# A change to a kernel

A Trainium2 kernel in raw Bass. Each change is traced through the code before it is run; then its result is given, and at the end why.

## The inputs

From the reference program:

~~~python
kernel_name = 'mk_metaformer_d4_conv_nchw256_r4_406051'
~~~

The reference program's inputs, by name, type and shape:

~~~text
x: float32 [8, 64, 16, 16]
L0_conv_Wq: float32 [64, 64]
L0_conv_bq: float32 [64]
L0_conv_Wk: float32 [64, 64]
L0_conv_bk: float32 [64]
L0_conv_Wv: float32 [128, 64]
L0_conv_bv: float32 [128]
L0_conv_Wf: float32 [64, 64]
L0_conv_bf: float32 [64]
L0_conv_bn_gamma: float32 [64]
L0_conv_bn_beta: float32 [64]
L0_conv_bn_mean: float32 [64]
L0_conv_bn_var: float32 [64]
L0_ffn_router_w: float32 [8, 64]
L0_ffn_w1: float32 [8, 64, 64]
L0_ffn_b1: float32 [8, 64]
L0_ffn_w2: float32 [8, 64, 64]
L0_ffn_b2: float32 [8, 64]
L1_conv_qkv_w: float32 [192, 64]
L1_conv_qkv_b: float32 [192]
L1_conv_fc_w: float32 [4, 4]
L1_conv_fc_b: float32 [4]
L1_conv_ln_g: float32 [16]
L1_conv_ln_b: float32 [16]
L1_conv_proj_w: float32 [64, 64]
L1_conv_proj_b: float32 [64]
L1_ffn_gate_w: float32 [64, 16]
L1_ffn_gate_b: float32 [16]
L1_ffn_w1: float32 [16, 64, 128]
L1_ffn_w2: float32 [16, 64, 128]
L1_ffn_w3: float32 [16, 128, 64]
L2_conv_phi_w: float32 [24, 256]
L2_conv_phi_b: float32 [24]
L2_conv_rms_w: float32 [256]
L2_conv_alpha_pre: float32 [1]
L2_conv_alpha_post: float32 [1]
L2_conv_alpha_res: float32 [1]
L2_conv_conv_w: float32 [64, 64, 3, 3]
L2_conv_conv_b: float32 [64]
L2_ffn_router_w: float32 [8, 64]
L2_ffn_w1: float32 [8, 64, 64]
L2_ffn_b1: float32 [8, 64]
L2_ffn_w2: float32 [8, 64, 64]
L2_ffn_b2: float32 [8, 64]
L3_conv_codebook: float32 [256, 64]
L3_ffn_gate_w: float32 [64, 8]
L3_ffn_gate_b: float32 [8]
L3_ffn_W1: float32 [8, 64, 128]
L3_ffn_b1: float32 [8, 128]
L3_ffn_W2: float32 [8, 128, 64]
L3_ffn_b2: float32 [8, 64]
~~~

## The kernel

This version passes the check below. Parts that the changes do not touch are left out, as marked.

~~~python
import concourse.bass as bass
from concourse import mybir
from contextlib import ExitStack
B, C, H, W = 8, 64, 16, 16
P = 128
NT = B * H * W // P
HALF = NT // 2
NPIX = H * W
DILS = (1, 2, 4, 8)
PADX = 8
CODES = 256
EPS_C, EPS_T = 1e-6, 1e-5
MOE = [dict(E=8, D2=64, act="gelu", skip=True, norm=True, swiglu=False),
       dict(E=16, D2=128, act="silu", skip=False, norm=True, swiglu=True),
       dict(E=8, D2=64, act="gelu", skip=True, norm=True, swiglu=False),
       dict(E=8, D2=128, act="gelu", skip=False, norm=False, swiglu=False)]
PACKS = {
    "x": [("xT", P, NT * C)],
    "c0": [("wqkv", P, 256), ("bqkv", P, 256), ("ident", P, P), ("headmask", P, 128),
           ("headmean", P, P), ("blockmask", P, 16), ("wf", P, 64), ("bf", P, 64), ("bng", P, 64), ("bnb", P, 64),
           ("bnm", P, 64), ("bnv", P, 64)],
    "c1": [("xR", P, NT * C)],
# ... lines 23 to 34 left out
STAGED = ("m0", "m1", "m2", "m3")
WSCALE = 64.0
CSCALE = 16.0
SPREAD = [0, 2]
DIRECT = [1, 3]
SPLIT = [("c0", "wqkv"), ("r", "rw0"), ("m0", "w1_0"), ("m0", "w2_0"), ("l1", "qkvw"), ("r", "rw1"), ("m1", "w1_1"),
         ("m1", "wu_1"), ("m1", "w2_1"), ("l2", "convw"), ("r", "rw2"), ("m2", "w1_2"), ("m2", "w2_2"), ("l2", "cbT"),
         ("r", "rw3"), ("m3", "w1_3"), ("m3", "w2_3")]
SPLIT_COLS = 512
PACK_OF = {name: pk for pk, name in SPLIT}
HIGHS = ["wqkv", "w1_1", "wu_1", "w2_1", "rw0", "w1_0", "w2_0", "qkvw", "rw1", "rw2", "w1_2", "w2_2", "rw3", "w1_3",
         "convw", "cbT", "w2_3"]
POOL_LOWS = ["wqkv", "w1_1", "wu_1", "convw", "cbT", "w2_3"]
VEC_LOWS = [name for name in HIGHS if name not in POOL_LOWS]
HALF_PACK = [("identh", P, P), ("rowshift", P, 3 * P), ("sel0", 16, 4 * P), ("sel3", 16, 8 * P)]
def pack_columns(spec):
    at, where = 0, {}
    for name, rows, cols in spec:
        where[name] = (at, rows, cols)
        at += cols
    return where, at
def metaformer(nc: bass.Bass, dram, codebook, out):
    fp32, fp16, i32, u32 = mybir.dt.float32, mybir.dt.float16, mybir.dt.int32, mybir.dt.uint32
    ALU = mybir.AluOpType
    ACT = mybir.ActivationFunctionType
    AX = mybir.AxisListType.X
    ctx = ExitStack()
    with ctx:
        def sb(name, shape, dt=fp32):
            return ctx.enter_context(nc.sbuf_tensor(name, shape, dt))
        def sem(name):
            return ctx.enter_context(nc.semaphore(name))
        packs, K = {}, {}
        kvx_mem = sb("kvx_mem", [P, 3 * (NT + 2 * PADX) * 2 * C])
        staged_at = NT * 256
        for pk, spec in PACKS.items():
            where, width = pack_columns(spec)
            if pk in STAGED:
                packs[pk] = kvx_mem[:, staged_at:staged_at + width]
                staged_at += width
            else:
                packs[pk] = sb("pack_" + pk, [P, width])[:, :]
            for name, (at, rows, cols) in where.items():
# ... lines 78 to 82 left out
        WH, WL = {}, {}
        for _, name in SPLIT + [("", "mix"), ("", "projs")]:
            cols = K[name].shape[1] if name in K else 64
            WH[name] = sb(name + "_high", [P, cols], fp16)[:, :]
            WL[name] = sb(name + "_low", [P, cols], fp16)[:, :]
# ... lines 88 to 160 left out
        DEPTH = 8
        HIGH_LAG, LOW_LAG, LAG, PLAIN_LAG = 2, 3, 5, 3
        ring = DEPTH * 512
        g = kvx_mem[:, 0:ring].rearrange("p (a c) -> p a c", a=DEPTH)
        gw = kvx_mem[:, ring:2 * ring].rearrange("p (a c) -> p a c", a=DEPTH)
        gh = kvx_mem[:, 2 * ring:5 * ring // 2].bitcast(fp16).rearrange("p (a c) -> p a c", a=DEPTH)
        gl = kvx_mem[:, 5 * ring // 2:3 * ring].bitcast(fp16).rearrange("p (a c) -> p a c", a=DEPTH)
        b2low = sb("b2low", [16, 65])
        b2both = sb("b2both", [16, 64], fp16)
        bank = [ctx.enter_context(nc.psum_tensor(f"bank{i}", [P, 512], fp32)) for i in range(8)]
        loaded = {pk: sem("loaded_" + pk) for pk in packs}
        S = {n: sem(n) for n in (
            "vec_step src_ready high_ready low_ready halves_T chan_act chan_vec weight_scaled weight_high weight_low_pool weight_low_vec "
            "consts_set qkv_out qkv_in sq_ready qk_normed q_T q_chan kv_out kv_sq "
            "norm_begun kvn_out heads_ready gate_out gmax_ready gexp_ready gated wf_in wf_out "
            "logits_out sub_ready exp_ready comb_ready comb_T comb_act comb_vec b2_ready "
            "h_out act_out cb_out weighted out_added routed b2_both base_ready unit_high unit_low_vec unit_low_pool second_out acc_in "
            "logit_product logit_summed value_product tap_row_summed kv1_out kv1_in shift_out shift_in att_sub att_exp mix_set mix_out pb_out pbias_in "
            "cent_ready fsq_ready proj_out "
            "pads_set stack_T stack_act xsum_ready pool_out phis_ready poolT_in co_out cz_ready "
            "ce_ready post_ready bias_added conv_out conv_scaled conv_added cb_sq norm_out norm_set z_squared zz_ready dot_out nd_ready max_ready idx_ready gathered0 gathered1 gathered2 gathered3 stored").split()}
        block = ctx.enter_context(nc.Block())
        chunks = 4
        SPL = ["ln0", "ln1", "ln2", "stk", "fln", "ln3", "ln4", "ln5", "ln6", "ln7"]
        TRN = [x for x in SPL if x != "ln4"]
        units = [m["E"] * m["D2"] // P for m in MOE]
        first_unit = [chunks * sum(units[:m]) for m in range(4)]
        def spreads(m):
            return chunks * sum(units[a] for a in SPREAD if a < m)
        def added_before(m):
            return chunks * sum(units[a] for a in DIRECT if a < m)
        def low_on_pool(m, k):
            return MOE[m]["swiglu"] or k % 2 == 1
        def lows(m, k, pool):
            before = sum(low_on_pool(a, b) == pool for a in range(m) for b in range(chunks * units[a]))
            return before + sum(low_on_pool(m, b) == pool for b in range(k + 1))
        AFTER_MOE = ("ln2", "ln4", "ln6")
        LOGIT_ORDER = [(r, i) for r in (1, 0, 2) for i in range(4)]
        SUMMED_BY_TENSOR = 0
        SHIFTS = [(i, r) for r in (0, 2) for i in range(4)]
        slots = [big[:, 768 * n:768 * n + 768] for n in range(6)] + \
                [pool_prod[:, 768 * n:768 * n + 768] for n in range(3)]
        logit_slots = [slots[4 + n % 4] for n in range(4)] + slots[0:4] + [slots[4 + n % 4] for n in range(4)]
        def taps(r, i, a, c0, c1):
            first = kvx[:, r, PADX - DILS[i]:PADX - DILS[i] + NT, a, c0:c1]
            (part, parts), (tile, tiles), (one, cols) = first.ap
            return bass.AP(first.tensor, first.offset,
                           [[part, parts], [DILS[i] * tile, 3], [tile, tiles], [one, cols]])
        @block.sync
        def _(sp):
            for pk in ("x", "r", "m1", "l2", "m3"):
                sp.dma_start(packs[pk], dram[pk]).then_inc(loaded[pk], 16)
            for c in range(chunks):
                sp.wait_ge(S["out_added"], added_before(3) + units[3] * (c + 1))
                t = slice(4 * c, 4 * c + 4)
                sp.dma_start(out[:, t, :], res[:, t, :]).then_inc(S["stored"], 16)
            sp.wait_ge(S["stored"], 16 * chunks)
        @block.gpsimd
        def _(pool):
            def scale_weights(names):
                for name in names:
                    pool.wait_ge(loaded[PACK_OF[name]], 16)
                    nc.gpsimd.tensor_scalar(K[name], K[name], WSCALE, 1.0, ALU.mult, ALU.mult)\
                        .then_inc(S["weight_scaled"], 1)
            def weight_lows(names):
                for name in names:
                    pool.wait_ge(S["weight_high"], HIGHS.index(name) + 1)
                    cols = K[name].shape[1]
                    for at in range(0, cols, SPLIT_COLS):
                        part = slice(at, min(at + SPLIT_COLS, cols))
                        last = nc.gpsimd.tensor_tensor(WL[name][:, part], K[name][:, part], WH[name][:, part],
                                                       ALU.subtract)
                    last.then_inc(S["weight_low_pool"], 1)
            nc.gpsimd.memset(zrow[:, :], 0.0).then_inc(S["consts_set"], 1)
            nc.gpsimd.memset(probe[:, :], 0.0).then_inc(S["consts_set"], 1)
            nc.gpsimd.memset(minus[:, :], -WSCALE / 2).then_inc(S["consts_set"], 1)
            scale_weights(["wqkv"])
            weight_lows(["wqkv"])
            scale_weights(["w1_1", "wu_1"])
            weight_lows(["w1_1", "wu_1"])
            scale_weights(["convw", "cbT", "w2_3"])
            pool.wait_ge(S["gexp_ready"], 4)
            weight_lows(["convw", "cbT", "w2_3"])
            def with_skip(m):
                pool.wait_ge(S["src_ready"], chunks * (SPL.index(f"ln{2 * m + 1}") + 1))
                nc.gpsimd.tensor_tensor(base[:, :, :], res[:, :, :], xn[:, :, :], ALU.add).then_inc(S["base_ready"], 1)
            def unit_lows(m):
                for k in range(chunks * units[m]):
                    if low_on_pool(m, k):
                        n = first_unit[m] + k
                        pool.wait_ge(S["unit_high"], n + 1)
                        nc.gpsimd.tensor_tensor(gl[:, n % DEPTH, :], gw[:, n % DEPTH, :], gh[:, n % DEPTH, :],
                                                ALU.subtract).then_inc(S["unit_low_pool"], 1)
            def plain_lows():
                pool.wait_ge(S["routed"], 1)
                for k in range(chunks * units[3]):
                    if low_on_pool(3, k):
                        n = first_unit[3] + k
                        pool.wait_ge(S["unit_high"], n + 1)
                        nc.gpsimd.tensor_tensor(gl[:, n % DEPTH, :], g[:, n % DEPTH, :], gh[:, n % DEPTH, :],
                                                ALU.subtract).then_inc(S["unit_low_pool"], 1)
            with_skip(0)
            unit_lows(0)
            pool.wait_ge(S["second_out"], chunks * units[0])
            for x in (0, PADX + NT):
                nc.gpsimd.memset(kvx[:, :, x:x + PADX, :, :].rearrange("p r x a c -> p r (x a c)"), 0.0)\
                    .then_inc(S["pads_set"], 1)
            unit_lows(1)
            nc.gpsimd.tensor_tensor(cb2, K["cbT"], K["cbT"], ALU.mult).then_inc(S["cb_sq"], 1)
            pool.wait_ge(S["post_ready"], 1)
            nc.gpsimd.tensor_tensor(base[:, :, :], res[:, :, :],
                                    cbs[:, :].unsqueeze(1).broadcast_to([P, NT, C]), ALU.add)\
                .then_inc(S["bias_added"], 1)
            pool.wait_ge(S["bias_added"], 1)
            pool.wait_ge(S["conv_scaled"], 2)
            nc.gpsimd.tensor_tensor(base[:, :, :], base[:, :, :], fx[:, :, :], ALU.add).then_inc(S["conv_added"], 1)
            with_skip(2)
            unit_lows(2)
            for x in range(NT):
                pool.wait_ge(S["idx_ready"], x + 1)
                nc.gpsimd.indirect_dma_start(
                    out=zq[:, x, :], out_offset=None, in_=codebook,
                    in_offset=bass.IndirectOffsetOnAxis(ap=ix8[:, x, 0:1], axis=0))\
                    .then_inc(S[f"gathered{x // 4}"], 16)
            plain_lows()
        @block.scalar
        def _(act):
            for pk in ("c0", "half", "c1", "m0", "l1", "m2"):
                act.dma_start(packs[pk], dram[pk]).then_inc(loaded[pk], 16)
            def high(name, c, src=xn):
                act.wait_ge(S["src_ready"], chunks * SPL.index(name) + c + 1)
                nc.scalar.activation(xt[:, 4 * c:4 * c + 4, 0, :], src[:, 4 * c:4 * c + 4, :], ACT.Copy)\
                    .then_inc(S["high_ready"], 1)
            def split(name, between=None):
                src = {"stk": stk, "fln": fx}.get(name, xn)
                for c in range(2 if name in AFTER_MOE else 0, chunks):
                    high(name, c, src)
                if between:
                    between()
                if name in TRN:
                    act.wait_ge(S["halves_T"], 2 * TRN.index(name) + 1)
                    nc.scalar.activation(xs[:, 0:1024], bank[6][:, :].bitcast(fp16), ACT.Copy)\
                        .then_inc(S["chan_act"], 1)
            def load_table(function):
                act.wait_ge(S["consts_set"], 2)
                nc.scalar.activation(probe[:, 1:2], probe[:, 0:1], function)
            def moe(m):
                cfg = MOE[m]
                E = cfg["E"]
                for h in range(2):
                    act.wait_ge(S["sub_ready"], 2 * m + h + 1)
                    t = slice(HALF * h, HALF * h + HALF)
                    nc.scalar.activation(rp[:, t, 0:E], rl[:, t, 0:E], ACT.Exp).then_inc(S["exp_ready"], 1)
                load_table(ACT.Silu if cfg["swiglu"] else ACT.Gelu)
                if m in SPREAD:
                    act.wait_ge(S["comb_T"], 2 * SPREAD.index(m) + 1)
                    nc.scalar.activation(cT[0:2 * E, 0:1024], bank[4][0:2 * E, :].bitcast(fp16), ACT.Copy)\
                        .then_inc(S["comb_act"], 1)
                N = chunks * units[m]
                if m == 3:
                    for k in range(N):
                        n = first_unit[m] + k
                        act.wait_ge(S["h_out"], n + 1)
                        if n >= DEPTH:
                            act.wait_ge(S["second_out"], n - DEPTH + 1)
                        for dst, done in ((g, "act_out"), (gh, "unit_high")):
                            nc.scalar.activation(dst[:, n % DEPTH, :], bank[k % 4][:, :], ACT.Gelu,
                                                 bias=K["b1_3"][:, k % units[m]:k % units[m] + 1],
                                                 scale=1 / WSCALE).then_inc(S[done], 1)
                    return
                for k in range(N + LAG + 1):
                    n = first_unit[m] + k
                    if k == N + 3:
                        high(f"ln{2 * m + 2}", 0)
                        high(f"ln{2 * m + 2}", 1)
                    if k < N:
                        act.wait_ge(S["h_out"], n + 1)
                        if n >= DEPTH:
                            act.wait_ge(S["second_out"], n - DEPTH + 1)
                        if cfg["swiglu"]:
                            nc.scalar.activation(g[:, n % DEPTH, :], bank[k % 2][:, :], ACT.Silu, scale=1 / WSCALE)\
                                .then_inc(S["act_out"], 1)
                        else:
                            nc.scalar.activation(g[:, n % DEPTH, :], bank[k % 4][:, :], ACT.Gelu,
                                                 bias=K[f"b1_{m}"][:, k % units[m]:k % units[m] + 1],
                                                 scale=1 / WSCALE).then_inc(S["act_out"], 1)
                    if HIGH_LAG <= k < N + HIGH_LAG:
                        n -= HIGH_LAG
                        act.wait_ge(S["weighted"], n + 1)
                        nc.scalar.activation(gh[:, n % DEPTH, :], gw[:, n % DEPTH, :], ACT.Copy)\
                            .then_inc(S["unit_high"], 1)
            def weight_high(name):
                if name in POOL_LOWS:
                    act.wait_ge(S["weight_scaled"], POOL_LOWS.index(name) + 1)
                else:
                    act.wait_ge(loaded[PACK_OF[name]], 16)
                nc.scalar.activation(WH[name], K[name], ACT.Copy, scale=1.0 if name in POOL_LOWS else WSCALE)\
                    .then_inc(S["weight_high"], 1)
            def square(n):
                act.wait_ge(S["qkv_in"], n + 1)
                nc.scalar.activation(big[:, 256 * n:256 * n + 256].rearrange("p (t c) -> p t c", c=P),
                                     qkv[:, 2 * n:2 * n + 2, 0:P], ACT.Square).then_inc(S["sq_ready"], 1)
# ... lines 363 to 423 left out
            def squares(h):
                nc.scalar.activation(fq[:, 8 * h:8 * h + 8, :], xn[:, 8 * h:8 * h + 8, :], ACT.Square)\
                    .then_inc(S["z_squared"], 1)
# ... lines 427 to 438 left out
        def _(dve):
            V = nc.vector
            steps = [0]
            def seq(ins):
                steps[0] += 1
                ins.then_inc(S["vec_step"], 1)
                dve.wait_ge(S["vec_step"], steps[0])
            def bc(ap, n):
                return ap.unsqueeze(len(ap.shape)).broadcast_to(list(ap.shape) + [n])
            def row(ap, n):
                return ap.unsqueeze(1).broadcast_to([ap.shape[0], n] + list(ap.shape[1:]))
            def rsqrt(dst, src, n):
                bits = seed[:, 0:n]
                seq(V.tensor_scalar(bits, src.bitcast(i32), 1, None, ALU.arith_shift_right))
                seq(V.tensor_scalar(dst.bitcast(i32), bits, -1.0, float(0x5F1FFFF9), ALU.mult, ALU.add))
                tmp, part = bits.bitcast(fp32), step_part[:, 0:n]
                seq(V.scalar_tensor_tensor(tmp, dst, -0.703952253, dst, ALU.mult, ALU.mult))
                seq(V.tensor_tensor(tmp, tmp, src, ALU.mult))
                seq(V.scalar_tensor_tensor(dst, tmp, 1.68191391, dst, ALU.add, ALU.mult))
                V.scalar_tensor_tensor(tmp, dst, -1.0, dst, ALU.mult, ALU.mult)
                seq(V.tensor_scalar_mul(part, dst, 3.0 / 8))
                seq(V.tensor_tensor(tmp, tmp, src, ALU.mult))
                seq(V.scalar_tensor_tensor(tmp, tmp, 10.0 / 3, tmp, ALU.add, ALU.mult))
                seq(V.scalar_tensor_tensor(dst, tmp, 5.0, part, ALU.add, ALU.mult))
            def low(name, c, src=xn):
                t = slice(4 * c, 4 * c + 4)
                dve.wait_ge(S["high_ready"], chunks * SPL.index(name) + c + 1)
                V.tensor_tensor(xt[:, t, 1, :], src[:, t, :], xt[:, t, 0, :], ALU.subtract)\
                    .then_inc(S["low_ready"], 1)
            def split(name):
                src = {"stk": stk, "fln": fx}.get(name, xn)
                for c in range(2 if name in AFTER_MOE else 0, chunks):
                    low(name, c, src)
                if name in TRN:
                    dve.wait_ge(S["halves_T"], 2 * TRN.index(name) + 2)
                    V.tensor_copy(xs[:, 1024:2048], bank[7][:, :].bitcast(fp16)).then_inc(S["chan_vec"], 1)
            def stats(src, x0, x1, eps, signal=False):
                for x in range(x0, x1):
                    last = V.bn_stats(bst[:, x, :], src[:, x, :])
                    if x == x0 and signal:
                        last.then_inc(S["norm_begun"], 1)
                seq(last)
# ... lines 481 to 488 left out
            def normed(src, x0, x1):
                seq(V.tensor_tensor(xn[:, x0:x1, :], src[:, x0:x1, :], bc(mean[:, x0:x1], C), ALU.subtract))
                for x in range(x0, x1, 4):
                    V.tensor_tensor(xn[:, x:x + 4, :], xn[:, x:x + 4, :], bc(rstd[:, x:x + 4], C), ALU.mult)\
                        .then_inc(S["src_ready"], 1)
            def code_distance(h):
                t = slice(8 * h, 8 * h + 8)
                dve.wait_ge(S["z_squared"], h + 1)
                seq(V.tensor_reduce(zz[:, t], fq[:, t, :], AX, ALU.add))
                V.tensor_scalar_mul(zz[:, t], zz[:, t], -1.0).then_inc(S["zz_ready"], 1)
            def ln(s, src, eps):
                x0 = 8 if f"ln{s}" in AFTER_MOE else 0
                stats(src, x0, NT, eps, signal=True)
                rsqrt(rstd[:, x0:NT], veps[:, x0:NT], NT - x0)
                normed(src, x0, NT)
                dve.wait_ge(S["src_ready"], chunks * SPL.index(f"ln{s}") + chunks)
                if s == 6:
                    code_distance(0)
                split(f"ln{s}")
            def alternate(ins):
                steps[0] += 1
                ins.then_inc(S["vec_step"], 1)
                dve.wait_ge(S["vec_step"], steps[0] - 1)
            def routing(m):
                cfg = MOE[m]
                E = cfg["E"]
                rank = row(K["rank8" if E == 8 else "rank16"], HALF)
                halves = (slice(0, HALF), slice(HALF, NT))
                A = [[a[:, t, 0:E] for a in (rl, rp, rk, o1, o2)] for t in halves]
                D = [[a[:, t] for a in rm] for t in halves]
                dve.wait_ge(S["logits_out"], m + 1)
                logits = bank[5][:, 0:NT * E].rearrange("p (t e) -> p t e", e=E)
                for (L, _, _, _, _), t in zip(A, halves):
                    if f"gb{m}" in K:
                        alternate(V.scalar_tensor_tensor(L, logits[:, t, :], 1 / WSCALE, row(K[f"gb{m}"], HALF),
                                                         ALU.mult, ALU.add))
                    else:
                        alternate(V.tensor_scalar_mul(L, logits[:, t, :], 1 / WSCALE))
                for (L, _, _, _, _), d in zip(A, D):
# ... lines 528 to 558 left out
                if cfg["norm"]:
                    for (_, Ex, _, _, _), d in zip(A, D):
                        alternate(V.tensor_reduce(d[5], Ex, AX, ALU.add))
                    if m != 1:
                        for d in D:
                            alternate(V.scalar_tensor_tensor(d[1], d[1], 1e-12, d[5], ALU.mult, ALU.max))
                total = 5 if m == 1 else 1
                for d in D:
                    alternate(V.reciprocal(d[2], d[total]))
                if m in DIRECT:
                    out_scale = 1 / (WSCALE * CSCALE) if cfg["swiglu"] else 1 / WSCALE
                    for (_, Ex, _, _, _), d in zip(A, D):
                        last = V.scalar_tensor_tensor(Ex, Ex, out_scale, bc(d[2], E), ALU.mult, ALU.mult)
                        if m == 3 and d is D[1]:
                            last.then_inc(S["routed"], 1)
                            dve.wait_ge(S["routed"], 1)
                        else:
                            alternate(last)
                    dve.wait_ge(S["vec_step"], steps[0])
                    return
                for (_, Ex, _, _, _), d in zip(A, D):
                    alternate(V.tensor_tensor(Ex, Ex, bc(d[2], E), ALU.mult))
# ... lines 581 to 592 left out
            def moe(m):
                cfg = MOE[m]
                routing(m)
                U = units[m]
                N = chunks * U
                if cfg["swiglu"]:
                    gated_units(m)
                    return
                if m == 3:
                    plain_units(m)
                    return
                for k in range(N + LAG + 1):
                    n = first_unit[m] + k
                    if k < N:
                        dve.wait_ge(S["act_out"], n + 1)
                        src = g[:, n % DEPTH, :]
                        dve.wait_ge(S["cb_out"], spreads(m) + k + 1)
                        V.tensor_tensor(gw[:, n % DEPTH, :], src, bank[4 + k % 2][:, :], ALU.mult)\
                            .then_inc(S["weighted"], 1)
                    if LOW_LAG <= k < N + LOW_LAG and not low_on_pool(m, k - LOW_LAG):
                        n -= LOW_LAG
                        dve.wait_ge(S["unit_high"], n + 1)
                        V.tensor_tensor(gl[:, n % DEPTH, :], gw[:, n % DEPTH, :], gh[:, n % DEPTH, :],
                                        ALU.subtract).then_inc(S["unit_low_vec"], 1)
                    if k == N and m < 3:
                        rsqrt(rstd[:, 0:8], veps[:, 0:8], 8)
                        normed(res, 0, 8)
                    if k == N + LAG and m < 3:
                        low(f"ln{2 * m + 2}", 0)
                        low(f"ln{2 * m + 2}", 1)
                    if k == LAG + 2 * U + 1 and m < 3:
                        dve.wait_ge(S["acc_in"], SPREAD.index(m) * chunks + 2)
                        stats(res, 0, 8, EPS_C)
                    if k > LAG and (k - LAG) % U == 0:
                        c = (k - LAG) // U - 1
                        dve.wait_ge(S["second_out"], first_unit[m] + U * (c + 1))
                        src = base if cfg["skip"] else res
                        if cfg["skip"]:
                            dve.wait_ge(S["base_ready"], m // 2 + 1)
# ... lines 632 to 636 left out
            def add_output(m, j):
                U = units[m]
                c, e = j // U, j % U
                dve.wait_ge(S["second_out"], first_unit[m] + j + 1)
                if j >= 1:
                    dve.wait_ge(S["out_added"], added_before(m) + j)
                for t in range(4):
                    x = 4 * c + t
                    last = V.scalar_tensor_tensor(res[:, x, :], bank[4 + j % 4][:, 64 * t:64 * t + 64],
                                                  rp[:, x, e:e + 1], res[:, x, :], ALU.mult, ALU.add)
                last.then_inc(S["out_added"], 1)
            def gated_units(m):
                U, N, n0 = units[m], chunks * units[m], first_unit[m]
                for k in range(N + LAG + 1):
                    if k < N:
                        dve.wait_ge(S["act_out"], n0 + k + 1)
                        V.scalar_tensor_tensor(gw[:, (n0 + k) % DEPTH, :], g[:, (n0 + k) % DEPTH, :], CSCALE / WSCALE,
                                               bank[2 + k % 2][:, :], ALU.mult, ALU.mult).then_inc(S["weighted"], 1)
                    j = k - LAG
                    if 0 <= j < N:
                        add_output(m, j)
                    if k == LAG + 2 * U + 1:
                        dve.wait_ge(S["out_added"], added_before(m) + 2 * U + 2)
                        stats(res, 0, 8, EPS_C)
                    if k == N:
                        rsqrt(rstd[:, 0:8], veps[:, 0:8], 8)
                        normed(res, 0, 8)
                    if k == N + LAG:
                        low(f"ln{2 * m + 2}", 0)
                        low(f"ln{2 * m + 2}", 1)
                dve.wait_ge(S["out_added"], added_before(m) + N)
            def plain_units(m):
                N, n0 = chunks * units[m], first_unit[m]
                for k in range(N + PLAIN_LAG):
                    if k < N and not low_on_pool(m, k):
                        n = n0 + k
                        dve.wait_ge(S["unit_high"], n + 1)
                        V.tensor_tensor(gl[:, n % DEPTH, :], g[:, n % DEPTH, :], gh[:, n % DEPTH, :],
                                        ALU.subtract).then_inc(S["unit_low_vec"], 1)
                    if k >= PLAIN_LAG:
                        add_output(m, k - PLAIN_LAG)
            dve.wait_ge(loaded["x"], 16)
            ln(0, K["xT"].rearrange("p (t c) -> p t c", c=C), EPS_C)
            def weight_lows(names):
                for name in names:
                    dve.wait_ge(S["weight_high"], HIGHS.index(name) + 1)
                    V.scalar_tensor_tensor(WL[name], K[name], WSCALE, WH[name], ALU.mult, ALU.subtract)\
                        .then_inc(S["weight_low_vec"], 1)
            dve.wait_ge(loaded["c0"], 16)
            for n in range(8):
                dve.wait_ge(S["qkv_out"], n + 1)
                V.scalar_tensor_tensor(qkv[:, 2 * n:2 * n + 2, :],
                                       bank[n % 4][:, :].rearrange("p (t c) -> p t c", c=256), 1 / WSCALE,
                                       row(K["bqkv"], 2), ALU.mult, ALU.add).then_inc(S["qkv_in"], 1)
                if n in (4, 6, 7):
                    n0, n1 = {4: (0, 3), 6: (3, 6), 7: (6, 8)}[n]
                    dve.wait_ge(S["sq_ready"], n1)
                    last = V.tensor_reduce(veps[:, 4 * n0:4 * n1],
                                           big[:, 256 * n0:256 * n1].rearrange("p (t c) -> p t c", c=64), AX, ALU.add)
            seq(last)
            seq(V.tensor_scalar(veps[:, 0:32], veps[:, 0:32], 1.0 / 64, 1e-8, ALU.mult, ALU.add))
            rsqrt(ms[:, :], veps[:, 0:32], 32)
            qk = qkv[:, :, 0:P].rearrange("p t (a c) -> p t a c", a=2)
            rq = ms[:, :].rearrange("p (t a) -> p t a", a=2)
            for a, dst in ((1, qk[:, :, 1, :]), (0, q1[:, :, :])):
                for t in (slice(0, HALF), slice(HALF, NT)):
                    V.tensor_tensor(dst[:, t, :], qk[:, t, a, :], bc(rq[:, t, a], 64), ALU.mult)\
                        .then_inc(S["qk_normed"], 1)
            seq(V.tensor_scalar_add(small[:, :], K["bnv"], 1e-5))
# ... lines 706 to 794 left out
            for n, (r, i) in enumerate(LOGIT_ORDER):
# ... lines 796 to 801 left out
                if r == SUMMED_BY_TENSOR:
                    last.then_inc(S["logit_product"], 1)
                else:
                    seq(last)
                    seq(V.tensor_reduce(bank[r][:, 96 * i:96 * i + 96], product.rearrange("p (g c) -> p g c", c=8), AX,
# ... lines 807 to 823 left out
            def outputs_in(i):
                dve.wait_ge(S["tap_row_summed"], 3 * i + 3)
                V.tensor_tensor(s3[:, i, :, :, :],
                                bank[2 + i][:, 0:256].rearrange("p (x h c) -> p x h c", h=2, c=8),
                                bc(total[:, i, :, :], 8), ALU.mult)
            for i in range(4):
                for r in range(3):
                    if i == 0:
                        dve.wait_ge(S["att_exp"], r + 1)
                    m = 3 * i + r
                    product = slots[m % 6] if i < 3 else slots[6 + r]
                    if 6 <= m < 9:
                        dve.wait_ge(S["tap_row_summed"], m - 5)
# ... lines 837 to 845 left out
                if i == 0:
                    seq(V.tensor_reduce(ls[:, :].rearrange("p (i g) -> p i g", i=4),
                                        le[:, :, :, :].rearrange("p i t g -> p i g t"), AX, ALU.add))
                    seq(V.reciprocal(ls[:, :], ls[:, :]))
                else:
                    outputs_in(i - 1)
            seq(V.tensor_reduce(stk[:, :, 48:64], pool_prod[:, :].rearrange("p (t x c) -> p x c t", t=9, c=16), AX,
# ... lines 853 to 911 left out
            M = hx[:, 8:24].rearrange("p (a b) -> p a b", b=4)
            MT = hx[:, 8:24].rearrange("p (a b) -> p b a", b=4)
            for step in range(40):
                v = M if step % 2 == 0 else MT
                total = V.tensor_reduce(rs4[:, :], v, AX, ALU.add)
                if step == 0:
# ... lines 918 to 960 left out
        def _(pe):
            T = nc.tensor
            ident = K["ident"]
            def transposed(name):
                for j in range(2):
                    if name in AFTER_MOE:
                        pe.wait_ge(S["acc_in"], chunks * SPREAD.index(AFTER_MOE.index(name)) + 3 + j)
                    for x in range(8):
                        if x % 4 == 0:
                            pe.wait_ge(S["low_ready"], chunks * SPL.index(name) + 2 * j + x // 4 + 1)
                        mm = T.transpose(bank[6 + j][:, :].bitcast(fp16)[:, P * x:P * x + P],
                                         xt[:, 8 * j + x, :, :].rearrange("p a c -> p (a c)"), K["identh"])
                    mm.then_inc(S["halves_T"], 1)
            def chan_ready(name):
                pe.wait_ge(S["chan_act"], TRN.index(name) + 1)
                pe.wait_ge(S["chan_vec"], TRN.index(name) + 1)
            def project(dst, x, name):
                T.matmul(dst, xs[:, P * x:P * x + P], WH[name], start=True, stop=False)
                return T.matmul(dst, xs[:, P * x:P * x + P], WL[name], start=False, stop=True)
            def keep_warm(n, unused=7):
                for _ in range(n):
                    T.matmul(bank[unused][:, :], xs[:, 0:P], xs[:, 0:512], start=True, stop=True)
            def warm_for_norm(s, n):
                pe.wait_ge(S["norm_begun"], s + 1)
                keep_warm(n, unused=2)
            def split_weights(name):
                if name in POOL_LOWS:
                    pe.wait_ge(S["weight_low_pool"], POOL_LOWS.index(name) + 1)
                else:
                    pe.wait_ge(S["weight_low_vec"], VEC_LOWS.index(name) + 1)
            def moe(m):
                cfg = MOE[m]
                E, U = cfg["E"], units[m]
                sel = K["sel3" if m == 3 else "sel0"]
                N = chunks * U
                n0 = first_unit[m]
                ahead = 0 if cfg["swiglu"] else 1
                early_units = 2 if cfg["swiglu"] else 4
                def first(k):
                    n, c, un = n0 + k, k // U, k % U
                    hb = 2 if cfg["swiglu"] else 4
                    if k >= hb:
                        pe.wait_ge(S["unit_high" if m == 3 else "act_out"], n - hb + 1)
                    if cfg["swiglu"] and k >= 2:
                        pe.wait_ge(S["weighted"], n - 1)
                    x = xs[:, 512 * c:512 * c + 512]
                    names = [(f"w1_{m}", bank[k % hb])] + ([("wu_1", bank[2 + k % 2])] if cfg["swiglu"] else [])
                    for name, dst in names:
                        T.matmul(dst[:, :], WH[name][:, P * un:P * un + P], x, start=True, stop=False)
                        mm = T.matmul(dst[:, :], WL[name][:, P * un:P * un + P], x, start=False, stop=True)
                    mm.then_inc(S["h_out"], 1)
                def spread(k):
                    n, c, un = n0 + k, k // U, k % U
                    if k >= 2:
                        pe.wait_ge(S["weighted"], n - 1)
                    T.matmul(bank[4 + k % 2][:, :], sel[:, P * un:P * un + P], cT[0:2 * E, 512 * c:512 * c + 512],
                             start=True, stop=True).then_inc(S["cb_out"], 1)
                def second(k):
                    n, c, un = n0 + k, k // U, k % U
                    out_bank = bank[4 + k % 4 if m in DIRECT else 6 + c % 2]
                    if m in DIRECT and k >= 4:
                        pe.wait_ge(S["out_added"], added_before(m) + k - 3)
                    if m == 3:
                        T.matmul(out_bank[:, 0:256], sel[:, P * un:P * un + P],
                                 b2both[:, :].unsqueeze(1).broadcast_to([16, 4, 64]),
                                 start=True, stop=False, skip_group_check=True)
                    if un == 0 and m in SPREAD:
                        if SPREAD.index(m) * chunks + c >= 2:
                            pe.wait_ge(S["acc_in"], SPREAD.index(m) * chunks + c - 1)
                        for t in range(4):
                            for b in range(2):
                                T.matmul(out_bank[:, 64 * t:64 * t + 64],
                                         cT[0:2 * E, 512 * c + P * t:512 * c + P * t + P], b2s[:, b, :],
                                         start=(t == 0 and b == 0), stop=False, skip_group_check=True)
                    pe.wait_ge(S["unit_high"], n + 1)
                    for part, a in ((gh, 0), (gl, 1)):
                        if a == 1:
                            on_pool = low_on_pool(m, k)
                            pe.wait_ge(S["unit_low_pool" if on_pool else "unit_low_vec"], lows(m, k, on_pool))
                        for t in range(4):
                            for b, w in ((0, WH), (1, WL)):
                                mm = T.matmul(out_bank[:, 64 * t:64 * t + 64],
                                              part[:, n % DEPTH, P * t:P * t + P],
                                              w[f"w2_{m}"][:, 64 * un:64 * un + 64],
                                              start=(cfg["swiglu"] and t == 0 and a == 0 and b == 0),
                                              stop=(a == 1 and (m in DIRECT or un == U - 1)),
                                              skip_group_check=True)
                    mm.then_inc(S["second_out"], 1)
                chan_ready(f"ln{2 * m + 1}")
                split_weights(f"w2_{m}")
                for x in range(NT):
                    mm = project(bank[5][:, E * x:E * x + E], x, f"rw{m}")
                mm.then_inc(S["logits_out"], 1)
                for k in range(early_units):
                    first(k)
                keep_warm(12)
                if m in SPREAD:
                    for j in range(2):
                        pe.wait_ge(S["comb_ready"], 2 * SPREAD.index(m) + j + 1)
                        for x in range(8):
                            mm = T.transpose(bank[4 + j][0:2 * E, :].bitcast(fp16)[:, P * x:P * x + P],
                                             c2[:, 8 * j + x, 0:2 * E], K["identh"])
                        mm.then_inc(S["comb_T"], 1)
                    keep_warm(6)
# ... lines 1065 to 1067 left out
                if m == 3:
                    pe.wait_ge(S["b2_both"], 1)
                    for k in range(N + PLAIN_LAG - 1):
                        if early_units <= k + ahead < N:
                            first(k + ahead)
                        if k >= PLAIN_LAG - 1:
                            second(k - PLAIN_LAG + 1)
                    return
                for k in range(N + LAG):
                    if early_units <= k + ahead < N:
                        first(k + ahead)
                    if k < N and m in SPREAD:
                        spread(k)
                    if k >= LAG:
# ... lines 1082 to 1095 left out
            for j in range(4):
                if j % 2 == 0:
                    pe.wait_ge(S["qk_normed"], j // 2 + 1)
                for e in range(2):
                    for h in range(2):
                        tt = 2 * (2 * j + e) + h
                        mm = T.matmul(bank[4][64 * h:64 * h + 64, P * j:P * j + P], qkv[:, tt, 64:128],
                                      qkv[:, tt, 128:256], start=(j == 0 and e == 0), stop=(j == 3 and e == 1),
                                      skip_group_check=True)
            mm.then_inc(S["kv_out"], 1)
# ... lines 1106 to 1165 left out
            for m in range(9):
                pe.wait_ge(S["value_product"], m + 1)
                for s in range(3):
                    mm = T.matmul(bank[2 + m // 3][:, 0:256], ident, slots[m % 6][:, 256 * s:256 * s + 256],
                                  start=(m % 3 == 0 and s == 0), stop=(m % 3 == 2 and s == 2))
                mm.then_inc(S["tap_row_summed"], 1)
            for name, weight, done in (("stk", "mix", "mix_out"), ("fln", "projs", "proj_out")):
                if name == "stk":
                    keep_warm(8, unused=5)
                else:
                    pe.wait_ge(S["fsq_ready"], 1)
                    keep_warm(12, unused=2)
                transposed(name)
                chan_ready(name)
                for x in range(NT):
                    mm = project(bank[x // 8][:, 64 * (x % 8):64 * (x % 8) + 64], x, weight)
                mm.then_inc(S[done], 1)
            warm_for_norm(3, 20)
            transposed("ln3")
# ... lines 1185 to 1208 left out
            for h in range(2):
                T.matmul(bank[h][:, :], zrow[:, 0:P], zrow[:, :], start=True, stop=False, skip_group_check=True)
            for x in range(NT):
                pe.wait_ge(S["stack_act"], x + 1)
                for x0, x1 in ((max(x - 1, 0), min(x + 2, 8)), (max(x - 1, 8), min(x + 2, NT))):
                    if x0 >= x1:
                        continue
                    dst = bank[x0 // 8][:, 64 * (x0 % 8):64 * (x0 % 8) + 64 * (x1 - x0)]
                    for r in range(3):
                        for w in (WH, WL):
                            taps = w["convw"][:, 192 * r + 64 * (x0 - x + 1):192 * r + 64 * (x1 - x + 1)]
                            mm = T.matmul(dst, stack[:, r, x, :], taps, start=False, stop=(x == NT - 1),
                                          skip_group_check=True)
                if x in (8, NT - 1):
# ... lines 1223 to 1231 left out
            for n in range(8):
                if n >= 4:
                    pe.wait_ge(S["nd_ready"], 2 * (n - 3))
                for x in (2 * n, 2 * n + 1):
                    dst = bank[n % 4][:, 256 * (x % 2):256 * (x % 2) + 256]
                    for a in range(2):
                        T.matmul(dst, minus[:, :], code_norm[:, a, :], start=(a == 0), stop=False)
                    for w in (WH, WL):
                        mm = T.matmul(dst, xs[:, P * x:P * x + P], w["cbT"], start=False, stop=(w is WL))
                mm.then_inc(S["dot_out"], 1)
            warm_for_norm(7, 16)
            transposed("ln7")
            moe(3)
def kernel(**inputs):
# ... lines 1246 to 1288 left out
    parts["lng"] = np.tile(v["L1_conv_ln_g"], 8)[:, None]
    parts["lnb"] = np.broadcast_to(np.tile(v["L1_conv_ln_b"], 8)[:, None], (P, P))
# ... lines 1291 to 1305 left out
    for name, E, per, size in (("sel0", 8, 2, 1.0), ("sel3", 8, 1, 1.0)):
        expert = np.arange(E // per * P) // (P // per)
        parts[name] = (np.tile(np.arange(E), 2)[:, None] == expert[None, :]) * size
    def pack(spec, dtype):
        where, width = pack_columns(spec)
        a = np.zeros((P, width), dtype)
        for name, (at, rows, cols) in where.items():
            a[0:rows, at:at + cols] = parts[name].astype(dtype) if dtype != np.float32 else parts[name]
        return a
    nc = bacc.Bacc("TRN2", target_bir_lowering=False, num_devices=1)
    arrays, dram = {}, {}
    for pk, spec in PACKS.items():
# ... lines 1318 to 1320 left out
    for name, a in arrays.items():
        dram[name[3:]] = nc.dram_tensor(name, a.shape, mybir.dt.from_np(a.dtype), kind="ExternalInput").ap()
    codebook = dram.pop("codebook")
    out = nc.dram_tensor("out_tokens", (P, NT, C), mybir.dt.float32, kind="ExternalOutput").ap()
    metaformer(nc, dram, codebook, out)
    r = run_bass_kernel_spmd(nc, [arrays], core_ids=[0])
    tokens = r.results[0]["out_tokens"]
    return tokens.reshape(B, H, W, C).transpose(0, 3, 1, 2)
~~~

## The check

Each version is built for the chip and then run in the instruction-level simulator with its race detector on. The run must end, and the outputs must be finite and agree with the reference within bounds. A version can fail by a data race, a semaphore race, a deadlock, NaN or inf, wrong values, a read of memory that it has not written, or a refusal by the build. The simulator fills memory that was never written with NaN and refuses most reads of bytes that still belong to an earlier tile.

## Change 1, to the kernel above

~~~diff
--- before.py
+++ after.py
@@ -194,6 +194,11 @@
         def lows(m, k, pool):
             before = sum(low_on_pool(a, b) == pool for a in range(m) for b in range(chunks * units[a]))
             return before + sum(low_on_pool(m, b) == pool for b in range(k + 1))
+        def high_on_vector(k):
+            return k % 4 == 2
+        def highs_by_scalar(k):
+            return highs_before_last + sum(not high_on_vector(a) for a in range(k + 1))
+        highs_before_last = first_unit[3]
         AFTER_MOE = ("ln2", "ln4", "ln6")
         LOGIT_ORDER = [(r, i) for r in (1, 0, 2) for i in range(4)]
         SUMMED_BY_TENSOR = 0
@@ -256,7 +261,7 @@
                 for k in range(chunks * units[3]):
                     if low_on_pool(3, k):
                         n = first_unit[3] + k
-                        pool.wait_ge(S["unit_high"], n + 1)
+                        pool.wait_ge(S["unit_high"], highs_by_scalar(k))
                         nc.gpsimd.tensor_tensor(gl[:, n % DEPTH, :], g[:, n % DEPTH, :], gh[:, n % DEPTH, :],
                                                 ALU.subtract).then_inc(S["unit_low_pool"], 1)
             with_skip(0)
@@ -323,7 +328,7 @@
                         act.wait_ge(S["h_out"], n + 1)
                         if n >= DEPTH:
                             act.wait_ge(S["second_out"], n - DEPTH + 1)
-                        for dst, done in ((g, "act_out"), (gh, "unit_high")):
+                        for dst, done in ((g, "act_out"), (gh, "unit_high"))[:1 if high_on_vector(k) else 2]:
                             nc.scalar.activation(dst[:, n % DEPTH, :], bank[k % 4][:, :], ACT.Gelu,
                                                  bias=K["b1_3"][:, k % units[m]:k % units[m] + 1],
                                                  scale=1 / WSCALE).then_inc(S[done], 1)
@@ -670,7 +675,11 @@
                 for k in range(N + PLAIN_LAG):
                     if k < N and not low_on_pool(m, k):
                         n = n0 + k
-                        dve.wait_ge(S["unit_high"], n + 1)
+                        if high_on_vector(k):
+                            dve.wait_ge(S["act_out"], n + 1)
+                            seq(V.tensor_copy(gh[:, n % DEPTH, :], g[:, n % DEPTH, :]))
+                        else:
+                            dve.wait_ge(S["unit_high"], highs_by_scalar(k))
                         V.tensor_tensor(gl[:, n % DEPTH, :], g[:, n % DEPTH, :], gh[:, n % DEPTH, :],
                                         ALU.subtract).then_inc(S["unit_low_vec"], 1)
                     if k >= PLAIN_LAG:
@@ -1000,7 +1009,11 @@
                     n, c, un = n0 + k, k // U, k % U
                     hb = 2 if cfg["swiglu"] else 4
                     if k >= hb:
-                        pe.wait_ge(S["unit_high" if m == 3 else "act_out"], n - hb + 1)
+                        if m == 3:
+                            pe.wait_ge(S["act_out"], n - hb + 1)
+                            pe.wait_ge(S["unit_high"], highs_by_scalar(k - hb))
+                        else:
+                            pe.wait_ge(S["act_out"], n - hb + 1)
                     if cfg["swiglu"] and k >= 2:
                         pe.wait_ge(S["weighted"], n - 1)
                     x = xs[:, 512 * c:512 * c + 512]
@@ -1032,7 +1045,7 @@
                                 T.matmul(out_bank[:, 64 * t:64 * t + 64],
                                          cT[0:2 * E, 512 * c + P * t:512 * c + P * t + P], b2s[:, b, :],
                                          start=(t == 0 and b == 0), stop=False, skip_group_check=True)
-                    pe.wait_ge(S["unit_high"], n + 1)
+                    pe.wait_ge(S["unit_high"], highs_by_scalar(k) if m == 3 else n + 1)
                     for part, a in ((gh, 0), (gl, 1)):
                         if a == 1:
                             on_pool = low_on_pool(m, k)
~~~

### Trace

1. Hunks in order.
 - Helpers: `high_on_vector(k)` is true for k%4==2. `highs_by_scalar(k)` is `first_unit[3]` plus the count of a<=k with a%4 != 2.
 - `plain_lows` (pool): the wait on `unit_high` changes from n+1 to `highs_by_scalar(k)`.
 - Scalar `moe(3)`: for k%4==2 only the `g`/`act_out` activation remains; the `gh`/`unit_high` one goes.
 - `plain_units` (vector): for k%4==2 it waits on `act_out`, then copies `g` to `gh` under `seq`. Other even k wait on `highs_by_scalar(k)`.
 - PE `first(k)`, m=3: waits on `act_out` and `unit_high` before `bank[k%4]` is rewritten.
 - PE `second(k)`, m=3: the wait before reading `gh` becomes `highs_by_scalar(k)`.

2. Constants. `units` = 4, 16, 4, 8, so `first_unit` = 0, 16, 80, 96 and N = 32 for m=3. Layers 0 to 2 give 96 increments of `unit_high`, one per unit, all from scalar. `highs_before_last` = 96 agrees. It is assigned after the function that names it but before any call, so the closure resolves. Values: k=0 gives 97, k=1 98, k=2 98, k=3 99, k=4 100, k=5 101, k=6 101, k=31 120. Scalar posts 24 increments in layer 3, total 120. No wait exceeds the supply.

3. Pool. It handles odd k, never k%4==2. At k=1 it waits for 98, which is the `gh` write of unit 97; at k=3 it waits for 99, unit 99's `gh`; at k=31 for 120. Each is the increment of the very write it reads, and `g` of the same unit was written by the preceding scalar instruction, scalar's queue being strict FIFO. This closes.

4. PE `first`. At k=4: `act_out` >= 97 and `unit_high` >= 97 cover both scalar reads of `bank[0]`. At k=6: `act_out` >= 99 and `unit_high` >= 98 cover unit 2, whose only bank read is now the `g` activation. At k=31: `act_out` >= 124 and `unit_high` >= `highs_by_scalar(27)` = 96+21 = 117 cover unit 27. The vector copy reads `g`, not the bank. The bank reuse closes.

5. Vector copy, reuse of the old slot. Unit k=2 is n=98, slot 2. Does anything still read the old `gh` of slot 2? Scalar waits for `second_out` >= 91 before writing `g` for n=98, and vector waits for `act_out` >= 99, so PE's reads of unit 90 are finished. The low of unit 90 (k=10 of layer 2, even) was made on vector itself, and PE's `second` of unit 90 waited for it before `second_out` reached 91, so the same chain covers that read too. At k=10 the same chain gives `second_out` >= 99, unit 98. Old readers are closed.

6. Vector copy then subtract. `seq(V.tensor_copy(gh..., g...))` increments `vec_step` and waits for the new count, so the next `tensor_tensor` sees `gh`. The Trainium skill, on the DRAIN, says the flush alone does not make such a read safe; the semaphore in `seq` does. fp32 SBUF to fp16 SBUF is a legal cast copy. `unit_low_vec` therefore follows the copy. Closes.

7. PE `second(k)` for k%4==2. Is its read of `gh` ordered after vector's copy? The loop is `for part, a in ((gh, 0), (gl, 1))`. The wait on `unit_low_vec` sits inside `if a == 1`, after all eight matmuls that read `gh`. Before them stand only, from k=4 on, the `out_added` wait, and `pe.wait_ge(S["unit_high"], highs_by_scalar(k) ...)`. For k=2 that is 98, met by scalar's `gh` of unit k=1. Vector's copy increments only `vec_step`, on which this part of PE has no wait.

8. Could an earlier PE wait carry the order at k=2? PLAIN_LAG is 3, so PE issues `second(k-2)` at loop trip k. `second(2)` comes at trip 4, after `first(5)`, which waits for `act_out` >= 98 and `unit_high` >= 98: unit 1 only. Not even `act_out` 99, unit 2's `g`, is required. `second(0)` and `second(1)` waited for the lows of units 0 and 1. `second(2)` has no `out_added` wait, since that needs k >= 4. Nothing reaches vector's trip 2.

9. Does the `out_added` wait close it for later k? `second(6)` waits for `added_before(3) + 3`, that is `add_output` of j=2. Vector runs `add_output(k - 3)` at trip k, so j=2 is at trip 5, one trip before the copy of k=6. `first(9)`, just ahead of `second(6)`, waits for `act_out` >= 102, unit 5, and `unit_high` >= 101. The copy of k=6 is not covered. At k=30, the last such unit, `second(30)` waits for j=26, done on vector at trip 29; the copy is at trip 30. Again unordered. The eight units 2, 6, ..., 30 are all exposed.

10. What PE sees. At k=2 PE can pass its wait while vector still waits for `act_out` >= 99, and the matmuls read slot 2 of `gh` holding unit 90's values. Those bytes are written ones, so it is no read of unwritten memory; the reading and the writing of `gh[:, 2, :]` are simply unordered. Wrong values would follow on such a schedule, but the missing edge exists on every schedule.

11. Remaining places. For k%4==0 the vector wait names scalar's own increment (k=4: 100). `g` reuse by scalar at k+8 waits for `second_out` of k, and PE's `second(k)` has waited for the low, which follows the copy. No wait cycle appears: vector's trip k needs `act_out` of k, scalar needs `h_out` of k, and PE's `first(k)` needs only k-4 and earlier. The left-out lines just before the m=3 loop of PE run before any of these units' `second` and cannot wait per unit for the copies.

12. Weighing. Counts, bank reuse and the copy's own hazards close. The `gh` read in `second(k)` for k%4==2 lost its producer's signal: scalar formerly posted n+1 for it, and vector posts nothing PE waits on before the read. The race detector should meet this first, at unit 98 in layer 3; wrong values rank second.

Verdict before the run: it fails with a data race (chance of passing: 3 in 100).

### Result

The version failed with a data race.

~~~text
RaceCondition: Single-core race (core 0)
READ(kvx_mem) without proper synchronization with prior op WRITE(kvx_mem) which is DVE instruction #1371, but this READ is only synchronized with DVE instructions through #1370.
Prior Instruction I-3716 : DVE TensorCopy wait:S[act_out]>=99 out=[dt.float16@kvx_mem_set+17408:[[24576, 128], [1, 512]]] in=[dt.float32@kvx_mem_set+1024:[[12288, 128], [1, 512]]]  update:S[vec_step]++1
Current Instruction I-7549 :  PE Matmult wait:S[unit_high]>=98 out=[dt.float32@bank6_set:[[512, 128], [1, 64]]] in=[dt.float16@w2_3_high_set+128:[[512, 128], [1, 64]], dt.float16@kvx_mem_set+17408:[[24576, 128], [1, 128]]] start_tensor_calc=False stop_tensor_calc=False tile_size=(128, 128) tile_position=(0, 0) 
~~~

## Trying a fix

Step 7 found this fault. The READ, I-7549, is the `gh` matmul of `second(2)`, released by `unit_high`>=98; the WRITE, I-3716, is vector's TensorCopy for unit 98, DVE #1371. PE is synchronized only through #1370.

~~~diff
--- before.py
+++ after.py
@@ -1047,4 +1047,6 @@
                                          start=(t == 0 and b == 0), stop=False, skip_group_check=True)
                     pe.wait_ge(S["unit_high"], highs_by_scalar(k) if m == 3 else n + 1)
+                    if m == 3 and high_on_vector(k):
+                        pe.wait_ge(S["unit_low_vec"], lows(m, k, False))
                     for part, a in ((gh, 0), (gl, 1)):
                         if a == 1:
~~~

For k=2, `lows(3, 2, False)` is 8+0+8+2 = 18, posted by the subtraction that follows the copy's `seq` wait, so all eight units' `gh` reads are ordered. The same wait already stood before the `gl` reads, so it adds no cycle: vector reaches trip k needing outputs only through `second(k - 4)`. A second fault could be hidden behind the first, but slot reuse, bank reuse and the other counts close. Chance of passing: 95 in 100.

The patched version passed the check.

The run confirms that the added wait orders unit 98's `gh` read and the check finds no further fault behind it; the patched version was not run on a chip. The race is closed, with more order than needed: in the eight units with k%4==2 the `gh` matmuls now wait for the subtraction as well as the copy. The `unit_high` wait kept beside it in those units is redundant. The copies stay on vector.

## Why change 1 failed

The deciding rule is that a reader on another engine needs a semaphore from the writer, or from work ordered after it. It rests on the Trainium skill's architecture page, which says that the engines synchronize only through semaphores and calls unsynchronized concurrent access to the same memory a real hazard. Before the change, PE's wait for `n + 1` protected these reads, because scalar posted it with its own `gh` write. A chip could multiply stale `gh` values (not run).

The trace in hindsight. The forecast of a data race was right. Step 7 decided it and holds. Step 8 rightly ruled out the earlier waits at k=2, and step 9 the `out_added` waits for later k. The result confirms the unit, the slot and the wait value; the detector reported the race, as step 12 expected. Step 11 touched left-out lines before the m=3 loop of PE; the message settles that they do not order this read. The patched version passed, which agrees with the steps that closed the counts and the reuse of banks and slots.

To carry over. When some iterations of a producer move to another engine, check every reader of the buffer for a wait, placed before its first read, on a semaphore that the new producer's write or a later instruction ordered after it increments, for a count that is reached only with that increment; lowering the old semaphore's count is not enough.
